# A change to a kernel

A Trainium2 kernel in Tile. Each change is traced through the code before it is run; then its result is given, and at the end why.

## The inputs

From the reference program:

~~~python
kernel_name = 'mk_gnn_resnorm_d1_gnn_r8_3df9fb'
_drawn_inputs = setup_inputs
def setup_inputs(seed: int=0):
    np.random.seed(seed)
    _w = jnp.asarray
    def _rec_inputs():
        import jax
        import jax.numpy as jnp
        _gk = jax.random.key(seed)
        x = -0.0006008 + 1.001 * jax.random.normal(jax.random.fold_in(_gk, 1), (6250, 128), jnp.float32)
        src = jax.random.randint(jax.random.fold_in(_gk, 2), (100000,), 0, 6250, jnp.int32)
        dst = jax.random.randint(jax.random.fold_in(_gk, 3), (100000,), 0, 6250, jnp.int32)
        _o = jnp.argsort(dst, stable=True)
        src = src[_o]
        dst = dst[_o]
        edge_attr_128 = 0.000167468 + 1.0002 * jax.random.normal(jax.random.fold_in(_gk, 11), (100000, 128), jnp.float32)
        return (x, src, dst, edge_attr_128)
    x, src, dst, edge_attr_128 = _rec_inputs()
    def _L0_gnn_setup():
        import jax, jax.numpy as jnp
        import numpy as np
        N_NODES = 2500
        N_EDGES = 40000
        D = 128
        LN_EPS = 1e-05
        key = jax.random.key(seed)
        k1, k2, k3, k4 = jax.random.split(key, 4)
        x = jax.random.normal(k1, (N_NODES, D), dtype=jnp.float32)
        edge_index = jax.random.randint(k2, (2, N_EDGES), 0, N_NODES, dtype=jnp.int64)
        edge_attr = jax.random.normal(k3, (N_EDGES, D), dtype=jnp.float32)
        W = jax.random.normal(k4, (3 * D, D), dtype=jnp.float32) / np.sqrt(3 * D)
        b = jnp.zeros((D,), dtype=jnp.float32)
        gamma = jnp.ones((D,), dtype=jnp.float32)
        beta = jnp.zeros((D,), dtype=jnp.float32)
        return {'x': x, 'edge_index': edge_index, 'edge_attr': edge_attr, 'W': W, 'b': b, 'gamma': gamma, 'beta': beta}
    _L0_gnn_all = _L0_gnn_setup()
    _L0_gnn_in = {k: v for k, v in _L0_gnn_all.items() if k in ('W', 'b', 'gamma', 'beta')}
    del _L0_gnn_all
    return {'x': x, 'src': src, 'dst': dst, 'edge_attr_128': edge_attr_128, 'L0_gnn_W': _L0_gnn_in['W'], 'L0_gnn_b': _L0_gnn_in['b'], 'L0_gnn_gamma': _L0_gnn_in['gamma'], 'L0_gnn_beta': _L0_gnn_in['beta']}
def setup_inputs(seed=0):
    import zlib
    import numpy as np
    out = dict(_drawn_inputs(seed))
    spreads = {'L0_gnn_b': (0.0, 0.1), 'L0_gnn_gamma': (1.0, 0.2), 'L0_gnn_beta': (0.0, 0.1)}
    factors = {}
    for name, (base, spread) in spreads.items():
        noise = np.random.default_rng([zlib.crc32(name.encode()), seed]).standard_normal(out[name].shape)
        drawn = base * np.exp(spread * noise) if base else spread * noise
        out[name] = jnp.asarray(drawn.astype(out[name].dtype))
    for name, factor in factors.items():
        out[name] = (out[name] * factor).astype(out[name].dtype)
    return out
~~~

## The kernel

This version passes the check below. Parts that the changes do not touch are left out, as marked.

~~~python
from contextlib import ExitStack
import concourse.bass as bass
import concourse.tile as tile
from concourse import mybir
from concourse._compat import with_exitstack
from concourse.masks import make_identity
F32 = mybir.dt.float32
BF16 = mybir.dt.bfloat16
F16 = mybir.dt.float16
I32 = mybir.dt.int32
AF = mybir.ActivationFunctionType
ALU = mybir.AluOpType
AX = mybir.AxisListType
P = 128
D = 128
LN_EPS = 1e-5
N = 6250
E = 100000
TILES = 782
LAST = E - (TILES - 1) * P
NB, BN = 50, 125
RUN = 8
NPAD = 6400
PT = 4
WN = 42
TABLES = [(0, 512), (0, 1536), (0, NPAD)]
PIECES = 196
TABLE_FROM = [0, 13, 45, PIECES]
HALF = PIECES // 2
BANKS = {"hp": 2, "sel": 3, "tr": 1}
# ... lines 31 to 40 stand in the diff
FN = 4
PG = 7
PG_AT = 192
XG = 4
ROW = 132
ACW = 130
MAGIC = 12582912.0
BIG = 1.0e4
TINY = 1.0e-12
def first_tiles():
    out = [0]
    for n, _, _, _ in SPLITS:
# ... lines 53 to 58 stand in the diff
    return t.unsqueeze(2).to_broadcast([t.shape[0], t.shape[1], n])
def row_bc(t, n):
    return t.unsqueeze(1).to_broadcast([t.shape[0], n, t.shape[1]])
def flat(t):
    return t.rearrange("p t d -> p (t d)")
def fast_path(ctx, tc, io, bad_d, found):
    nc = tc.nc
    first_tile = first_tiles()
    const = ctx.enter_context(tc.tile_pool(name="const", bufs=1))
    dram = ctx.enter_context(tc.tile_pool(name="dram", bufs=1, space=bass.MemoryType.DRAM))
    psum = ctx.enter_context(tc.tile_pool(name="psum", bufs=1, space=bass.MemoryType.PSUM))
    xb_d = [dram.tile([3, hi - lo, D], BF16, name=f"xb_d{k}") for k, (lo, hi) in enumerate(TABLES)]
    written = mybir.DependencyInfo(mybir.DependencyClass.Sync, mybir.DependencyReason.DATA)
    done = []
    def pe(i, cost=1):
# ... lines 74 to 81 stand in the diff
    early = ExitStack()
    setup = early.enter_context(tc.tile_pool(name="setup", bufs=1))
    proj_pool = early.enter_context(tc.tile_pool(name="proj", bufs=2))
    xT_of = {}
    def load_x(g, k):
        xT = proj_pool.tile([P, XG * P], F32, name="xT", bufs=3)
        n = min(XG * P, (NPAD, TABLES[1][1])[k] - g * XG * P)
        nc.sync.dma_start(xT[:, :n], io[("xT", "xN")[k]][:, g * XG * P:g * XG * P + n])
        xT_of[g, k] = xT
    n0 = SPLITS[0][3][0]
    b_bc = const.tile([P, D], F32, name="b_bc")
    gamma_bc = const.tile([P, D], F32, name="gamma_bc")
    beta_bc = const.tile([P, D], F32, name="beta_bc")
    w3 = const.tile([P, 3, D], F32, name="w3")
    w_in = io["W"].rearrange("(k p) d -> p k d", p=P)
    src_i = setup.tile([P, TILES], I32, name="src_i")
    dst_i = setup.tile([HALF, 2, PT * P], I32, name="dst_i")
    base_i = setup.tile([1, PIECES], I32, name="base_i")
    dst0_i = setup.tile([1, BY_PE, PT * P], I32, name="dst0_i")
    DG = 2
    held = {}
    def edge_feats(q):
        t0 = q * PT
        g = min(DG, PIECES - q)
        eT = edge.tile([P, DG * PT * P], F32, name="eT", bufs=3)
        for n in ([(0, g)] if q else [(i, 1) for i in range(g)]):
            c0, c1 = n[0] * PT * P, min((n[0] + n[1]) * PT * P, (TILES - t0) * P)
# ... lines 109 to 118 left out
    nc.scalar.dma_start(gamma_r, dram_ap(io["gamma"], 0, [[D, 1], [1, D]]))
    nc.sync.dma_start(src_i[:, :n0], io["srcT"][:, :n0])
    nc.scalar.dma_start(dst0_i, dram_ap(io["dstC"], 0, [[BY_PE * PT * P, 1], [PT * P, BY_PE],
# ... lines 122 to 133 left out
    def late_loads():
        nc.scalar.dma_start(w3[:, 0, :], w_in[:, 0, :])
        for t, v in ((b_bc, io["b"]), (beta_bc, io["beta"]), (gamma_bc, io["gamma"])):
            nc.scalar.dma_start(t, dram_ap(v, 0, [[0, P], [1, D]]))
# ... lines 138 to 148 left out
    beside_t = psum.tile([P, 512], F32, name="beside")
    beside, counts = beside_t[:, :PG_AT], beside_t[:, PG_AT:]
    iota_p, zero_p, at = beside[:, 0:P], beside[:, P:P + 1], beside[:, P + 8:P + 8 + NB]
    part = const.tile([P, 1], F32, name="part")
    before = const.tile([P, P], BF16, name="before")
# ... lines 154 to 157 left out
    minus_h = const.tile([P, P], BF16, name="minus_h")
    spare = const.tile([P, TMAX], F32, name="spare")
    part_w = const.tile([P, 1], F32, name="part_w")
    over_w = const.tile([P, 2], F32, name="over_w")
    def constants():
        nc.vector.tensor_copy(iota_p, iota_i)
        nc.vector.tensor_copy(iota_row, iota_i)
        nc.vector.tensor_copy(part, part_i)
        nc.vector.memset(zero_p, 0.0)
        nc.vector.tensor_scalar(over_w[:, 0:1], part, WN - 0.5, float(WN), op0=ALU.is_gt,
                                op1=ALU.mult)
        nc.vector.tensor_scalar(over_w[:, 1:2], part, 2 * WN - 0.5, float(WN), op0=ALU.is_gt,
                                op1=ALU.mult)
        nc.vector.tensor_scalar(before, iota_row, part, None, op0=ALU.is_gt)
        nc.vector.tensor_tensor(part_w, part, over_w[:, 0:1], op=ALU.subtract)
        nc.vector.tensor_tensor(part_w, part_w, over_w[:, 1:2], op=ALU.subtract)
        nc.vector.tensor_copy(ident_h, ident)
        nc.vector.tensor_scalar(minus_h, ident, -1.0, None, op0=ALU.mult)
    def more_constants():
        nc.vector.tensor_copy(ident_f16, ident)
        nc.vector.tensor_scalar(minus_f16, ident, -1.0, None, op0=ALU.mult)
        nc.vector.tensor_scalar(twice_f16, ident, 2.0, None, op0=ALU.mult)
    empty = const.tile([P, RUN, ROW], F32, name="empty")
    none = const.tile([P, 2], F32, name="none")
    nc.vector.memset(none[:, 0:1], 0.0)
    nc.vector.memset(none[:, 1:2], 200.0)
    def clean():
# ... lines 185 to 195 stand in the diff
    wmean = const.tile([P, 4], F32, name="wmean")
    w = const.tile([P, 3, D], F32, name="w")
    bias = const.tile([P, D], F32, name="bias")
    sgn_r = const.tile([1, D], BF16, name="sgn_r")
    def signs():
        nc.vector.tensor_scalar(gamma_r, gamma_r, 0.0, 2.0, op0=ALU.is_ge, op1=ALU.mult)
        nc.vector.tensor_scalar(sgn_r, gamma_r, -1.0, None, op0=ALU.add)
        spread = psum.tile([P, 512], F32, name="pa")[:, :D]
        nc.tensor.matmul(spread, ones_h[0:1, :], sgn_r, start=True, stop=True)
        nc.scalar.copy(sgn, spread)
    def weights(j0, j1):
        nc.vector.tensor_reduce(wsum[:, j0:j1], w3[:, j0:j1, :], axis=AX.X, op=ALU.add)
        nc.vector.tensor_scalar(wmean[:, j0:j1], wsum[:, j0:j1], 1.0 / D, None, op0=ALU.mult)
        for j in range(j0, j1):
            nc.vector.scalar_tensor_tensor(w[:, j, :], w3[:, j, :], wmean[:, j:j + 1], sgn,
                                           op0=ALU.subtract, op1=ALU.mult)
    def biases():
        nc.vector.tensor_reduce(wsum[:, 3:4], b_bc.unsqueeze(1), axis=AX.X, op=ALU.add)
        nc.vector.tensor_scalar(wmean[:, 3:4], wsum[:, 3:4], 1.0 / D, None, op0=ALU.mult)
        nc.vector.scalar_tensor_tensor(bias, b_bc, wmean[:, 3:4], sgn, op0=ALU.subtract,
                                       op1=ALU.mult)
    bkt = const.tile([P, TILES], F32, name="bkt")
    bkt_h = const.tile([P, TILES], BF16, name="bkt_h")
    sloc = const.tile([P, TILES], F32, name="sloc")
    src_f = setup.tile([P, TILES], F32, name="src_f")
    def source_blocks(t0, t1, part=None):
        c = slice(t0, t1)
# ... lines 223 to 234 left out
    def source_places(t0, t1, c):
# ... lines 236 to 238 left out
        for s, (_, k, _, _) in enumerate(SPLITS):
# ... lines 240 to 244 left out
        if t1 == TILES:
            for p0 in range(LAST, P, 32):
                nc.vector.memset(bkt_h[p0:p0 + 32, TILES - 1:TILES], 99.0)
# ... lines 248 to 262 left out
    def windows():
        nc.scalar.copy(flat(dst_f), flat(dst_i))
# ... lines 265 to 268 left out
        nc.gpsimd.dma_start(drel_d.rearrange("(p h) e -> p (h e)", h=2), flat(drel))
# ... lines 270 to 297 left out
    xa = tabs.tile([P, NB, 3 * D], BF16, name="xa")
    acc = tabs.tile([P, NB, ACW], F32, name="acc")
    n_proj = [-(-NB // XG), TABLES[1][1] // (XG * P)]
    n_banks = 0
    def store_part(xb_t, i):
        nc.sync.dma_start(dram_ap(xb_d[0], i * TABLES[0][1] * D, [[XG * D, P], [1, XG * D]]),
                          flat(xb_t[:, i]))
    def project(g, k):
# ... lines 306 to 309 left out
        name = ("sel", "sel", "tr", "sel")[n_banks % 4]
        n_banks += 1
        ps = psum.tile([P, XG, P], F32, name=name, bufs=BANKS[name])
        for j in range(m):
            nc.tensor.matmul(ps[:, j, :], xT[:, j * P:(j + 1) * P], w[:, min(k, 1), :],
                             start=j == 0, stop=j == m - 1, skip_group_check=True)
        yield
        full = ps[:, :m, :]
        if k == 0:
            o = [xa[:, t0:t0 + m, i * D:(i + 1) * D] for i in range(3)]
# ... lines 320 to 324 left out
        for i in range(2):
# ... lines 326 to 329 left out
            nc.tensor.matmul(full, minus_h, o[i], start=False, stop=True, skip_group_check=True)
            yield
        if g == 0 and k == 1:
# ... lines 333 to 335 left out
            nc.sync.dma_start(
                dram_ap(xb_d[1], 0, [[XG * D, P], [TABLES[1][1] * D, 3], [1, XG * D]]),
# ... lines 338 to 341 left out
        if k == 1:
            n0 = g * XG * P
            for (lo, hi), t in zip(TABLES[:2], xb_d):
                if lo <= n0 < hi:
                    nc.sync.dma_start(
                        dram_ap(t, (n0 - lo) * D, [[XG * D, P], [(hi - lo) * D, 3], [1, XG * D]]),
                        xb_t.rearrange("p i t d -> p i (t d)"))
        if k == 2:
            nc.sync.dma_start(
                dram_ap(xb_d[2], t0 * D, [[NB * D, P], [NPAD * D, 3], [1, m * D]]),
                xb_t[:, :, :m, :].rearrange("p i t d -> p i (t d)"))
        yield
    room = [const.tile([P, NB], F32, name=f"room{s}") for s in range(len(SPLITS))]
# ... lines 355 to 357 left out
    def places(s, t0, T):
        cap = SPLITS[s][1] * P
# ... lines 360 to 365 left out
        early = t0 < SPLITS[0][3][0] + SPLITS[0][3][1]
        parts = [(0, NB)] if early else [(0, NB // 2), (NB // 2, NB)]
        for b0, b1 in parts:
            nc.vector.tensor_tensor(oh_v[:, b0:b1, :], row_bc(bkt_h[:, t0:t0 + T], b1 - b0),
                                    col_bc(iota_p[:, b0:b1], T), op=ALU.is_equal)
            yield
        for b0, b1 in parts:
            nc.vector.tensor_tensor_scan(flat(sc_v[:, b0:b1, :]), flat(oh_v[:, b0:b1, :]),
                                         zero_p.to_broadcast([P, (b1 - b0) * T]),
                                         sc_v[:, b0 - 1, T - 1:T] if b0 else 0.0,
# ... lines 376 to 387 left out
        nc.vector.tensor_tensor(at, room[s], ps[:, 0:NB], op=ALU.add)
        nc.vector.tensor_tensor(room[s], room[s], ps[:, NB:2 * NB], op=ALU.add)
        nc.vector.tensor_tensor(at, at, end[:, :NB], op=ALU.subtract)
        for b0, b1 in parts:
            nc.vector.tensor_tensor(far_v[:, b0:b1, :], oh_v[:, b0:b1, :],
                                    col_bc(at[:, b0:b1], T), op=ALU.mult)
            if not early:
                nc.scalar.activation(flat(sc_v[:, b0:b1, :]), flat(sc_v[:, b0:b1, :]), AF.Square)
# ... lines 396 to 404 left out
        else:
# ... lines 406 to 411 left out
            for k, (wt, v, back) in enumerate(terms):
                for b in range(0, NB, PG):
# ... lines 414 to 417 left out
                    nc.tensor.matmul(sums[:, skip:c1 - c0], wt, row,
                                     start=(k == 0 and b == 0),
                                     stop=(k == len(terms) - 1 and b + PG >= NB),
                                     skip_group_check=True)
# ... lines 422 to 441 left out
    def check_early():
        n = place_pool.tile([P, NB], F32, name="n_edges")
        nc.vector.tensor_scalar(n, room[0], SPLITS[0][2] - 0.5, None, op0=ALU.is_gt)
        nc.vector.tensor_reduce(bad[:, 4:5], n.unsqueeze(1), axis=AX.X, op=ALU.max)
    def check_room(s):
        for s, r in [(s, room[s])]:
            _, k, f, _ = SPLITS[s]
# ... lines 449 to 465 left out
    HS, HG = 9, 3
    hs_of = [const.tile([P, HG * PT, ROW], F32, name=f"hs{i}") for i in range(HS // HG)]
    for h in hs_of:
        nc.gpsimd.memset(h[:, :, D:ROW], 0.0)
# ... lines 470 to 475 left out
    def edge_loads(q):
# ... lines 477 to 483 left out
        if q >= BY_PE:
            c1 = g * PT * P
            nc.sync.dma_start(
                db[:, :c1], dram_ap(drel_d, t0 * P, [[0, P], [1, c1]]))
# ... lines 488 to 499 left out
    def edge_hot(q):
# ... lines 501 to 505 left out
        if q < BY_PE:
            db = psum.tile([P, PT * P], F32, name="sel", bufs=BANKS["sel"])
# ... lines 508 to 511 left out
    def edges(s, q):
# ... lines 513 to 517 left out
        hp = psum.tile([P, PT, P], F32, name="hp", bufs=2)
        for j in range(m):
            at = slice(j * P, (j + 1) * P)
            pe(nc.tensor.matmul(hp[:, j, :], eT[:, at], w[:, 2, :], start=j == 0, stop=False,
                                skip_group_check=True), 4)
        for j in range(m):
            at = slice(j * P, (j + 1) * P)
            pe(nc.tensor.matmul(hp[:, j, :], oh[:3 * WN, at], win[:3 * WN, :],
                                start=False, stop=j == m - 1, skip_group_check=True))
        held["hp", q] = hp
    def evict(s, q):
        t0 = q * PT
        m = min(PT, TILES - t0)
        hs, hp = hs_all[q % HS], held.pop(("hp", q))
        if q % HG == 0:
            fill(q, HG)
        nc.scalar.copy(hs[:, :m, 0:D], hp[:, :m, :])
# ... lines 535 to 537 left out
    def scatters(n, tied):
        total, seen, at = sum(c for _, c in done), 0, []
        for i, c in done:
            seen += c
            while len(at) < n and seen * n >= (len(at) + 1) * total:
                at.append(i)
        done.clear()
        for k, (s, q, j) in enumerate(waiting[:n]):
            t = q * PT + j
            parts = P if t < TILES - 1 else LAST
            i = nc.gpsimd.indirect_dma_start(
                out=sorted_d[s][:, :],
                out_offset=bass.IndirectOffsetOnAxis(ap=place_i[:parts, t:t + 1], axis=0),
                in_=hs_all[q % HS][:parts, j, :], in_offset=None,
            )
            if tied:
                tc.add_manual_dep(i.ins, at[k].name, written, reason="rows behind products")
            tc.declare_no_dep(i.ins, group=f"scatter{s}", reason="rows of different edges")
            tc.add_to_no_dep_group(f"scatter{s}", i.ins)
            if q < EARLY:
                tc.declare_no_dep(i.ins, group="clear", reason="see check_early")
                tc.add_to_no_dep_group("early", i.ins)
        del waiting[:n]
    late = {}
    def open_late():
        early.close()
        late["blk"] = ctx.enter_context(tc.tile_pool(name="blk", bufs=2))
        late["fin"] = ctx.enter_context(tc.tile_pool(name="fin", bufs=2))
        late["turn"] = 0
        late["msg"] = [late["blk"].tile([P, KMAX, ACW], F32, name=f"msg{i}", bufs=1)
                       for i in range(MS)]
        for m in late["msg"]:
            nc.vector.memset(m[:, :, D:ACW], 1.0)
# ... lines 571 to 577 stand in the diff
    beta2 = const.tile([P, D], F32, name="beta2")
    rg = const.tile([P, D], F32, name="rg")
    def cuts():
        t = beta2
        nc.vector.tensor_tensor(g2, gamma_bc, sgn, op=ALU.mult)
        nc.vector.tensor_scalar(t, g2, 1.0e-30, None, op0=ALU.max)
        nc.vector.reciprocal(rg, t)
        nc.vector.tensor_tensor(t, rg, beta_bc, op=ALU.mult)
        nc.vector.tensor_scalar(t, t, -1.0, BIG, op0=ALU.mult, op1=ALU.min)
        nc.vector.tensor_scalar(cut, t, -BIG, None, op0=ALU.max)
        nc.vector.tensor_scalar(t, t, BIG, None, op0=ALU.is_ge)
        nc.vector.scalar_tensor_tensor(t, g2, TINY, t, op0=ALU.is_lt, op1=ALU.max)
        nc.vector.tensor_reduce(bad[:, 5:6], t.unsqueeze(1), axis=AX.X, op=ALU.max)
    AB = 4
    n_xs = -(-NB // AB)
    def acc_load(i):
        b0, m = i * AB, min(AB, NB - i * AB)
        nc.sync.dma_start(acc[:, b0:b0 + m, 0:D],
                          io["xblk"][:, b0 * D:(b0 + m) * D].rearrange("p (b d) -> p b d", d=D))
    def acc_scale(i0, i1):
        if i0 == 0:
            nc.vector.memset(acc[:, :, D:ACW], 0.0)
            late["rg"] = psum.tile([P, PT, P], F32, name="sel", bufs=BANKS["sel"])[:, 0, :]
            nc.vector.tensor_copy(late["rg"], rg)
        for i in range(i0, i1):
            b0, m = i * AB, min(AB, NB - i * AB)
# ... lines 604 to 627 stand in the diff
            self.ohe = blk.tile([P, KMAX, P], F32, name="ohe", bufs=4)
            nc.vector.tensor_tensor(self.ohe[:, :k, :],
                                    self.hl[:, :k, D:D + 1].to_broadcast([P, k, P]),
                                    row_bc(iota_p, k), op=ALU.is_equal)
        def turn(self):
            self.ohn = late["blk"].tile([P, KMAX, P], BF16, name="ohn", bufs=2)
            half = self.ohe.bitcast(BF16)
            for j0, m in [(0, self.k)]:
                tr = psum.tile([P, PT, P], F32, name="tr", bufs=BANKS["tr"]).bitcast(BF16)
                tr = tr.rearrange("p t (h d) -> p (t h) d", h=2)
                for j in range(m):
                    pe(nc.tensor.transpose(tr[:, j, :], half[:, j0 + j, 1::2], ident_h))
                self.tr = tr
        def turned(self):
            nc.scalar.copy(self.ohn[:, :self.k, :], self.tr[:, :self.k, :])
        def seed(self, g):
            j0, m = self.groups[g]
            self.sel[g] = psum.tile([P, PT, P], F32, name="sel", bufs=BANKS["sel"])
            nc.scalar.copy(self.sel[g][:, :m, :], self.hl[:, j0:j0 + m, 0:D])
        def pick(self, g):
            j0, m = self.groups[g]
            if g in self.sel:
                sel = self.sel[g]
            else:
                name = "hp" if (g + self.p * len(self.groups)) % 2 else "sel"
                sel = psum.tile([P, PT, P], F32, name=name, bufs=BANKS[name])
                nc.tensor.matmul(sel[:, :m, :], ident, self.hl[:, j0:j0 + m, 0:D], start=True,
# ... lines 655 to 665 stand in the diff
            sq = blk.tile([P, PT, P], F32, name="sq")
            for j in range(m):
                nc.scalar.activation(sq[:, j, :], self.sel[g][:, j, :], AF.Square,
                                     accum_out=ss[:, j:j + 1])
            std = blk.tile([P, PT], F32, name="std", bufs=4)
            nc.scalar.activation(std[:, :m], ss[:, :m], AF.Sqrt, bias=eps, scale=1.0 / D)
            self.std[g] = std
        def root(self, g):
            m = self.groups[g][1]
            self.rstd[g] = late["blk"].tile([P, PT], F32, name="rstd", bufs=4)
            nc.vector.reciprocal(self.rstd[g][:, :m], self.std[g][:, :m])
        def scale(self, g):
            j0, m = self.groups[g]
            rstd = self.rstd[g]
            for j in range(m):
                nc.vector.scalar_tensor_tensor(self.msg[:, j0 + j, 0:D], self.sel[g][:, j, :],
                                               rstd[:, j:j + 1], cut, op0=ALU.mult, op1=ALU.max)
        def sums(self, i=0):
            k = self.kp
# ... lines 685 to 694 stand in the diff
                                    op=ALU.add)
    beta_p = counts[:, 0:D]
    def beta_row():
        nc.vector.tensor_copy(beta_p, beta_bc)
# ... lines 699 to 714 stand in the diff
            nc.vector.tensor_tensor(self.ohe[:, :k, :],
                                    self.hl[:, :k, D:D + 1].to_broadcast([P, k, P]),
                                    row_bc(iota_p, k), op=ALU.is_equal)
        def turn(self):
            self.ohn = late["blk"].tile([P, KMAX, P], BF16, name="ohn", bufs=2)
            half = self.ohe.bitcast(BF16)
            tr = psum.tile([P, PT, P], F32, name="tr", bufs=BANKS["tr"]).bitcast(BF16)
            self.tr = tr.rearrange("p t (h d) -> p (t h) d", h=2)
            for j in range(self.k):
                nc.tensor.transpose(self.tr[:, j, :], half[:, j, 1::2], ident_h)
        def turned(self):
            nc.scalar.copy(self.ohn[:, :self.k, :], self.tr[:, :self.k, :])
        def seed(self, g, engine):
            j0, m = g * self.kp, self.kp
            name = "hp" if (self.p0 + g) % 4 == 3 else "sel"
            sel = psum.tile([P, PT, P], F32, name=name, bufs=BANKS[name])
            if engine is nc.scalar:
                nc.scalar.copy(sel[:, :m, :], self.hl[:, j0:j0 + m, 0:D])
            else:
                nc.tensor.matmul(sel[:, :m, :], ident, self.hl[:, j0:j0 + m, 0:D], start=True,
                                 stop=False, skip_group_check=True)
            self.sel[g] = sel
        def pick(self, g, engine=None):
            j0, m = g * self.kp, self.kp
# ... lines 739 to 749 stand in the diff
            for g in range(self.n):
                sq = blk.tile([P, PT, P], F32, name="sq")
                for j in range(self.kp):
                    jj = g * self.kp + j
                    nc.scalar.activation(sq[:, j, :], self.sel[g][:, j, :], AF.Square,
                                         accum_out=ss[:, jj:jj + 1])
            self.std = blk.tile([P, KMAX], F32, name="std8", bufs=3)
            nc.scalar.activation(self.std[:, :self.k], ss[:, :self.k], AF.Sqrt, bias=eps,
                                 scale=1.0 / D)
        def root(self):
            self.rstd = late["blk"].tile([P, KMAX], F32, name="rstd8", bufs=3)
            nc.vector.reciprocal(self.rstd[:, :self.k], self.std[:, :self.k])
            self.msg = late["msg"][late["turn"] % MS]
            late["turn"] += 1
        def scale(self, g):
            for j in range(self.kp):
                jj = g * self.kp + j
                nc.vector.scalar_tensor_tensor(self.msg[:, jj, 0:D], self.sel[g][:, j, :],
# ... lines 768 to 789 stand in the diff
            self.y = y[:, :m, :]
            engine.tensor_tensor(self.y, acc[:, b0:b0 + m, 0:D], row_bc(g2, m), op=ALU.mult)
        def stats(self):
            self.total = late["fin"].tile([P, FN], F32, name="total", bufs=4)
            for j in range(self.m):
                nc.vector.scalar_tensor_tensor(self.y[:, j, :], beta_p,
                                               acc[:, self.b0 + j, D:D + 1], self.y[:, j, :],
                                               op0=ALU.mult, op1=ALU.add,
                                               accum_out=self.total[:, j:j + 1])
        def var(self):
            fin = late["fin"]
            fsq = late["blk"].tile([P, PT, P], F32, name="sq")
            var = fin.tile([P, FN], F32, name="var", bufs=2)
            for j in range(self.m):
                nc.scalar.activation(fsq[:, j, :], self.y[:, j, :], AF.Square, scale=-float(D),
                                     bias=self.total[:, j:j + 1], accum_out=var[:, j:j + 1])
            self.fstd = fin.tile([P, FN], F32, name="fstd", bufs=3)
            nc.scalar.activation(self.fstd[:, :self.m], var[:, :self.m], AF.Sqrt, bias=eps,
                                 scale=1.0 / D ** 3)
        def norm(self):
            fin, m = late["fin"], self.m
            self.frstd = fin.tile([P, FN], F32, name="frstd", bufs=3)
            nc.vector.reciprocal(self.frstd[:, :m], self.fstd[:, :m])
            self.shift = fin.tile([P, FN], F32, name="shift", bufs=3)
            nc.vector.scalar_tensor_tensor(self.shift[:, :m], self.total[:, :m], -1.0 / D,
                                           self.frstd[:, :m], op0=ALU.mult, op1=ALU.mult)
        def end(self, last=None):
# ... lines 817 to 829 left out
            nc.sync.dma_start(io["out"][:, self.b0 * D:(self.b0 + m) * D], flat(y))
    n_split = len(SPLITS)
    def run(g, n=1):
        for _ in range(n):
# ... lines 834 to 836 left out
    for s in range(n_split):
        t = first_tile[s]
        for T in SPLITS[s][3]:
# ... lines 840 to 846 left out
    def warm_up(n):
        for _ in range(n):
            ps = psum.tile([P, PT, P], F32, name="hp", bufs=2)
            nc.tensor.matmul(flat(ps), ones_h, row_bc(ones_h, PT), start=True, stop=True)
# ... lines 851 to 899 left out
    for n, (want, g, T, s) in enumerate(pieces):
# ... lines 901 to 919 left out
    for s in range(n_split - 1):
        n = 0 if SPLITS[s][1] > 2 else TWINS if s == n_split - 2 else NB // 4
# ... lines 922 to 949 left out
    def work(n):
        nonlocal n_steps
        for _ in range(n):
# ... lines 953 to 975 left out
    def clear_pairs(s, n):
        for p0 in range(cleared[s], min(cleared[s] + n, NB // 2)):
            i = clear(s, p0, 1, nc.sync)
# ... lines 979 to 981 left out
            cleared[s] = p0 + 1
    ahead = 3
    for s, (n_tiles, _, _, _) in enumerate(SPLITS):
        p0, p1 = first_tile[s] // PT, -(-first_tile[s + 1] // PT)
        slots = p1 - p0
        for i in range(slots):
            q = p0 + i
# ... lines 989 to 1028 left out
    units = [Unit(sum(sizes[:i]), n) for i, n in enumerate(sizes)]
    n = len(units)
    late["turn"] = len(pairs)
    def at(i):
        return 0 <= i < n
    def tail(i):
        u = lambda j: units[i + j]
        if at(i - 1):
            u(-1).root()
            u(-1).scale(0)
        if at(i):
            u(0).pick(0)
        if at(i - 1) and u(-1).n > 1:
            u(-1).scale(1)
        if at(i):
            if u(0).n > 1:
                u(0).pick(1, nc.scalar if i <= 3 else None)
        if at(i + 2):
            u(2).ones()
            if at(i + 4):
                u(4).load()
        if at(i - 3):
            u(-3).var()
        if at(i + 1):
            u(1).turn()
        if at(i):
            u(0).square()
        if at(i + 1):
            u(1).turned()
# ... lines 1058 to 1064 stand in the diff
        if at(i - 3):
            u(-3).norm()
            u(-3).end()
    n_tail = 4 * (len(pairs) - 1) + LEAD + 4
    work(n_tail - n_steps)
    for i in range(3):
        units[i].load()
    work(3)
    units[0].ones()
    units[3].load()
    work(1)
    units[0].turn()
    work(1)
    units[0].turned()
    work(1)
    units[0].pick(0, nc.scalar)
    units[1].ones()
    work(2)
    units[1].turn()
    units[0].square()
    work(n_tail + 11 - n_steps)
    assert not steps_at and not others and all(cleared[s] == NB // 2 for s in cleared)
    units[2].ones()
    units[4].load()
    units[1].turned()
    for i in range(1, n - 1):
        tail(i)
    tc.no_sync_barrier()
    tc.mark_branch_hint_location("general", "LikelyTaken", engines=(
        mybir.EngineType.PE, mybir.EngineType.DVE, mybir.EngineType.Activation,
        mybir.EngineType.Pool, mybir.EngineType.SP))
    a, b, c, d = units[-4:]
    assert c.n == d.n == 1
    c.root()
    c.scale(0)
    d.pick(0)
    d.square()
    a.var()
    c.sums(0)
    d.root()
# ... lines 1105 to 1116 stand in the diff
    c.stats()
    c.var()
    for u in (b, d, c):
        u.norm()
        u.end(nc.scalar if u is d else nc.vector)
    order.close()
@with_exitstack
def gnn_resnorm_kernel(ctx, tc, io):
    nc = tc.nc
    keep = ctx.enter_context(tc.tile_pool(name="keep", bufs=1))
    bad_t = keep.tile([1, 1], I32, name="bad_t")
    with ExitStack() as inner:
        found = []
        fast_path(inner, tc, io, bad_t, found)
    with tc.If(found[0] > 0, preferred_fallthrough_block=True, label="general"):
        with ExitStack() as inner:
            general_path(inner, tc, io)
G_CHUNK = 16
G_GROUP = 4
G_NODES = 8
def general_path(ctx, tc, io):
    nc = tc.nc
    src, dst, ea = io["src"], io["dst"], io["ea"]
    n_rows = -(-(N + P) // P) * P
    zrows = n_rows // P
    const = ctx.enter_context(tc.tile_pool(name="g_const", bufs=1))
    dram = ctx.enter_context(tc.tile_pool(name="g_dram", bufs=1, space=bass.MemoryType.DRAM))
    psum = ctx.enter_context(tc.tile_pool(name="g_psum", bufs=2, space=bass.MemoryType.PSUM))
    xa_d = dram.tile([N, D], F32, name="g_xa_d")
    xb_d = dram.tile([N, D], F32, name="g_xb_d")
    tables = [dram.tile([n_rows, D], F32, name=f"g_acc{k}") for k in range(G_GROUP)]
    groups = [(b0, min(G_NODES, NB - b0)) for b0 in range(0, NB, G_NODES)]
    def by_block(t, b0, n):
        return dram_ap(t, b0 * D, [[NB * D, BN], [D, n], [1, D]])
    x_sb = const.tile([P, NB, D], F32, name="g_x_sb")
    nc.sync.dma_start(flat(x_sb), io["xblk"])
# ... lines 1153 to 1161 left out
    for t, v in ((b_bc, io["b"]), (gamma_bc, io["gamma"]), (beta_bc, io["beta"])):
        nc.scalar.dma_start(t, dram_ap(v, 0, [[0, P], [1, D]]))
# ... lines 1164 to 1167 left out
    before = const.tile([P, P], F32, name="g_before")
    nc.vector.tensor_scalar(before, kmm, 0.0, None, op0=ALU.is_ge)
# ... lines 1170 to 1173 left out
    with tc.tile_pool(name="g_node", bufs=2) as node:
# ... lines 1175 to 1178 left out
        for b0, n in groups:
            xa = node.tile([P, G_NODES, D], F32, name="g_xa")
            xb = node.tile([P, G_NODES, D], F32, name="g_xb")
            for j in range(n):
                pt = psum.tile([P, G_GROUP, D], F32, name="g_pt")
                nc.tensor.transpose(pt[:, 0, :BN], x_sb[:BN, b0 + j, :], ident[:BN, :BN])
                xT = node.tile([P, D], F32, name="g_xT")
                nc.scalar.copy(xT[:, :BN], pt[:, 0, :BN])
                ph = psum.tile([P, G_GROUP, D], F32, name="g_ph")
                nc.tensor.matmul(ph[:BN, 0:2, :], xT[:, :BN], wn, start=True, stop=True)
                nc.vector.tensor_tensor(xa[:BN, j, :], ph[:BN, 0, :], b_bc[:BN], op=ALU.add)
                nc.scalar.copy(xb[:BN, j, :], ph[:BN, 1, :])
            for t, o in ((xa, xa_d), (xb, xb_d)):
                nc.sync.dma_start(by_block(o, b0, n), t[:BN, :n, :])
# ... lines 1193 to 1196 left out
        parts = P if n else E - e0
        chunks.append((e0, parts, max(n, 1)))
        e0 += parts * max(n, 1)
    def rows_ap(t, row0, parts, per_part, row):
        return dram_ap(t, row0 * row, [[per_part * row, parts], [1, per_part * row]])
    with tc.tile_pool(name="g_load", bufs=2) as load, tc.tile_pool(name="g_work", bufs=2) as work:
        for e0, parts, n in chunks:
            et = load.tile([P, G_CHUNK, D], F32, name="g_et")
            nc.sync.dma_start(flat(et[:parts, :n, :]), rows_ap(ea, e0, parts, n, D))
# ... lines 1206 to 1210 left out
            nc.sync.dma_start(srow[:parts, :parts * n],
                              dram_ap(src, e0, [[0, parts], [1, parts * n]]))
# ... lines 1213 to 1218 left out
            for j0 in range(0, n, G_GROUP):
                m = min(G_GROUP, n - j0)
                ga = work.tile([P, G_GROUP, D], F32, name="g_ga")
                gb = work.tile([P, G_GROUP, D], F32, name="g_gb")
                for t, tab, ix in ((ga, xa_d, si), (gb, xb_d, di)):
                    for j in range(m):
                        nc.gpsimd.indirect_dma_start(
                            out=t[:parts, j, :], out_offset=None, in_=tab[:, :],
                            in_offset=bass.IndirectOffsetOnAxis(
                                ap=ix[:parts, j0 + j:j0 + j + 1], axis=0),
# ... lines 1229 to 1231 left out
                for j in range(m):
                    nc.vector.scalar_tensor_tensor(
                        same[:parts, j, :parts], srow_t[:, j0 + j, :],
                        sf[:parts, j0 + j:j0 + j + 1], before[:parts, :parts],
# ... lines 1236 to 1238 left out
                nc.vector.scalar_tensor_tensor(
                    first[:parts, :m], count[:parts, :m], 1.5, soff[:parts, j0:j0 + m],
# ... lines 1241 to 1245 left out
                pt = psum.tile([P, G_GROUP, D], F32, name="g_pt")
                for j in range(m):
                    nc.tensor.transpose(pt[:, j, :parts], et[:parts, j0 + j, :],
# ... lines 1249 to 1251 left out
                ph = psum.tile([P, G_GROUP, D], F32, name="g_ph")
# ... lines 1253 to 1278 left out
                msg = work.tile([P, G_GROUP, D], F32, name="g_msg")
                nc.scalar.activation(msg[:parts, :m, :], z[:parts, :m, :], AF.Relu)
                pm = psum.tile([P, G_GROUP, D], F32, name="g_pm")
                for j in range(m):
                    nc.tensor.matmul(pm[:parts, j, :], same[:parts, j, :parts], msg[:parts, j, :],
# ... lines 1284 to 1292 left out
    with tc.tile_pool(name="g_fin", bufs=2) as fin:
        for b0, n in groups:
            accs = []
            for k, t in enumerate(tables):
                a = fin.tile([P, G_NODES, D], F32, name=f"g_a{k}")
                (nc.sync, nc.scalar)[k % 2].dma_start(a[:BN, :n, :], by_block(t, b0, n))
                accs.append(a[:BN, :n, :])
            a0 = accs[0]
            for a in accs[1:] + [x_sb[:BN, b0:b0 + n, :]]:
# ... lines 1302 to 1315 left out
            nc.sync.dma_start(io["out"][:BN, b0 * D:(b0 + n) * D], flat(y[:BN, :n, :]))
# ... lines 1317 to 1350 left out
~~~

## The check

Each version is built for the chip and then run in the instruction-level simulator with its race detector on. The run must end, and the outputs must be finite and agree with the reference within bounds. A version can fail by a data race, a semaphore race, a deadlock, NaN or inf, wrong values, a read of memory that it has not written, or a refusal by the build. The simulator fills memory that was never written with NaN and refuses most reads of bytes that still belong to an earlier tile. Tile gives a tile its slot at its first write; tiles of one tag take their slots in the order in which the code first writes them, while other ready work may be reordered; a deadlock over slots is found when the kernel is built.

## Change 1, to the kernel above

~~~diff
--- before.py
+++ after.py
@@ -31,10 +31,11 @@
 SPLITS = [(168, 4, 320, [12, 24, 44, 44, 44]),
           (124, 3, 192, [42, 42, 40]),
           (124, 3, 192, [42, 42, 40]),
-          (124, 3, 192, [42, 42, 40]),
           (80, 2, 128, [40, 40]),
           (80, 2, 128, [40, 40]),
-          (82, 2, 128, [42, 40])]
+          (80, 2, 128, [40, 40]),
+          (68, 2, 128, [34, 34]),
+          (58, 1.5, 96, [30, 28])]
 EARLY = 19
 TMAX = 44
 BY_PE = 4
@@ -53,6 +54,12 @@
         out.append(out[-1] + n)
     assert out[-1] == TILES
     return out
+def pair_rows(s):
+    return int(2 * SPLITS[s][1]) * P
+def shares(kp, j):
+    if j % 2 == 0 and j == kp - 1:
+        return [(h, slice(h * P // 2, (h + 1) * P // 2)) for h in range(2)]
+    return [(j % 2, slice(0, P))]
 def dram_ap(t, offset, ap):
     return bass.AP(tensor=t.tensor, offset=t.offset + offset, ap=ap)
 def col_bc(t, n):
@@ -74,8 +81,8 @@
         done.append((i.ins, cost))
         return i
     drel_d = dram.tile([PIECES, PT * P], BF16, name="drel_d")
-    sorted_d = [dram.tile([NB * k * P + n * P, ROW], F32, name=f"sorted{s}")
-                for s, (n, k, _, _) in enumerate(SPLITS)]
+    sorted_d = [dram.tile([NB // 2 * pair_rows(s) + n * P, ROW], F32, name=f"sorted{s}")
+                for s, (n, _, _, _) in enumerate(SPLITS)]
     tabs = ctx.enter_context(tc.tile_pool(name="tabs", bufs=1))
     place_pool = ctx.enter_context(tc.tile_pool(name="place", bufs=1))
     edge = ctx.enter_context(tc.tile_pool(name="edge", bufs=2))
@@ -185,11 +192,11 @@
         nc.scalar.copy(flat(empty), none[:, 0:1].to_broadcast([P, RUN * ROW]))
         nc.scalar.copy(empty[:, :, D], none[:, 1:2].to_broadcast([P, RUN]))
     def clear(s, p0, n, queue):
-        _, k, f, _ = SPLITS[s]
-        parts = 2 * (k * P - f) // RUN
+        f, rows = SPLITS[s][2], pair_rows(s)
+        parts = (rows - 2 * f) // RUN
         return queue.dma_start(
-            dram_ap(sorted_d[s], 2 * (p0 * k * P + f) * ROW,
-                    [[RUN * ROW, parts], [2 * k * P * ROW, n], [1, RUN * ROW]]),
+            dram_ap(sorted_d[s], (p0 * rows + 2 * f) * ROW,
+                    [[RUN * ROW, parts], [rows * ROW, n], [1, RUN * ROW]]),
             row_bc(flat(empty[:parts, :, :]), n))
     sgn = const.tile([P, D], F32, name="sgn")
     wsum = const.tile([P, 4], F32, name="wsum")
@@ -571,7 +578,7 @@
         for _ in range(BANKS["sel"]):
             sel = psum.tile([P, PT, P], F32, name="sel", bufs=BANKS["sel"])
             nc.tensor.matmul(flat(sel), ones_h, row_bc(ones_h, PT), start=True, stop=True)
-    KMAX = 2 * max(k for _, k, _, _ in SPLITS)
+    KMAX = int(2 * max(k for _, k, _, _ in SPLITS))
     MS = 2
     cut = const.tile([P, D], F32, name="cut")
     g2 = const.tile([P, D], F32, name="g2")
@@ -604,24 +611,30 @@
             nc.vector.tensor_tensor(acc[:, b0:b0 + m, 0:D], acc[:, b0:b0 + m, 0:D],
                                     row_bc(late["rg"], m), op=ALU.mult)
     loaded = {}
+    def load_rows(s, p, rows):
+        k, at = pair_rows(s) // P, p * pair_rows(s) * ROW
+        m = k // 2 * 2
+        nc.sync.dma_start(flat(rows[:, :m, :]),
+                          dram_ap(sorted_d[s], at, [[m * ROW, P], [1, m * ROW]]))
+        if m < k:
+            for h, c in shares(k, m):
+                nc.sync.dma_start(rows[c, m, :],
+                                  dram_ap(sorted_d[s], at + (m * P + h) * ROW,
+                                          [[2 * ROW, P // 2], [1, ROW]]))
     def load_pairs(s, p, n):
-        k = 2 * SPLITS[s][1]
+        k = pair_rows(s) // P
         rows = late["blk"].tile([P, KMAX, ROW], F32, name="hl", bufs=4)
         for i in range(n):
-            nc.sync.dma_start(flat(rows[:, i * k:(i + 1) * k, :]),
-                              dram_ap(sorted_d[s], (p + i) * k * P * ROW,
-                                      [[k * ROW, P], [1, k * ROW]]))
+            load_rows(s, p + i, rows[:, i * k:(i + 1) * k, :])
         loaded[s, p] = rows
     class Pairs:
         def __init__(self, turn, s, p, n):
-            self.s, self.p, self.n, self.kp = s, p, n, 2 * SPLITS[s][1]
+            self.s, self.p, self.n, self.kp = s, p, n, pair_rows(s) // P
             self.k = n * self.kp
             self.msg = late["msg"][turn % MS]
             m = -(-self.k // -(-self.k // PT))
             self.groups = [(j0, min(m, self.k - j0)) for j0 in range(0, self.k, m)]
             self.sel, self.std, self.rstd = {}, {}, {}
-        def block(self, j):
-            return 2 * (self.p + j // self.kp) + j % 2
         def ones(self):
             blk, k = late["blk"], self.k
             self.hl = loaded.pop((self.s, self.p))
@@ -655,11 +668,12 @@
                                  stop=False, skip_group_check=True)
                 self.sel[g] = sel
             for j in range(m):
-                b = self.block(j0 + j)
-                for i in range(3):
-                    pe(nc.tensor.matmul(sel[:, j, :], self.ohn[:, j0 + j, :],
-                                        xa[:, b, i * D:(i + 1) * D], start=False,
-                                        stop=j == m - 1 and i == 2, skip_group_check=True))
+                p, jj = self.p + (j0 + j) // self.kp, (j0 + j) % self.kp
+                for h, c in shares(self.kp, jj):
+                    for i in range(3):
+                        pe(nc.tensor.matmul(sel[c, j, :], self.ohn[:, j0 + j, c],
+                                            xa[:, 2 * p + h, i * D:(i + 1) * D], start=False,
+                                            stop=j == m - 1 and i == 2, skip_group_check=True))
         def square(self, g):
             blk, m = late["blk"], self.groups[g][1]
             ss = blk.tile([P, PT], F32, name="ss", bufs=4)
@@ -685,10 +699,11 @@
             pa_t = psum.tile([P, 512], F32, name="pa")
             self.pa = pa_t[:, :2 * ACW].rearrange("p (h d) -> p h d", h=2)
             for h in range(2):
-                for j in range(h, k, 2):
-                    pe(nc.tensor.matmul(self.pa[:, h, :], self.ohe[:, i * k + j, :],
-                                        self.msg[:, i * k + j, :],
-                                        start=(j == h), stop=(j == k - 2 + h)), 4)
+                parts = [(j, c) for j in range(k) for g, c in shares(k, j) if g == h]
+                for j, c in parts:
+                    pe(nc.tensor.matmul(self.pa[:, h, :], self.ohe[c, i * k + j, :],
+                                        self.msg[c, i * k + j, :],
+                                        start=(j == h), stop=(j == parts[-1][0])), 4)
         def add(self, i=0):
             b = 2 * (self.p + i)
             nc.vector.tensor_tensor(acc[:, b:b + 2, :], acc[:, b:b + 2, :], self.pa,
@@ -699,16 +714,14 @@
     class Unit:
         def __init__(self, p0, n):
             self.p0, self.n, self.s = p0, n, len(SPLITS) - 1
-            self.kp = 2 * SPLITS[self.s][1]
+            self.kp = pair_rows(self.s) // P
             self.k, self.b0, self.m = n * self.kp, 2 * p0, 2 * n
             self.sel = {}
         def load(self):
             self.hl = late["blk"].tile([P, KMAX, ROW], F32, name="hl", bufs=4)
             for i in range(self.n):
                 j0 = i * self.kp
-                nc.sync.dma_start(flat(self.hl[:, j0:j0 + self.kp, :]),
-                                  dram_ap(sorted_d[self.s], (self.p0 + i) * self.kp * P * ROW,
-                                          [[self.kp * ROW, P], [1, self.kp * ROW]]))
+                load_rows(self.s, self.p0 + i, self.hl[:, j0:j0 + self.kp, :])
         def ones(self):
             k = self.k
             self.ohe = late["blk"].tile([P, KMAX, P], F32, name="ohe", bufs=4)
@@ -739,11 +752,12 @@
             self.seed(g, engine)
             sel = self.sel[g]
             for j in range(m):
-                b = 2 * (self.p0 + g) + j % 2
-                for i in range(3):
-                    nc.tensor.matmul(sel[:, j, :], self.ohn[:, j0 + j, :],
-                                     xa[:, b, i * D:(i + 1) * D], start=False,
-                                     stop=j == m - 1 and i == 2, skip_group_check=True)
+                for h, c in shares(m, j):
+                    for i in range(3):
+                        nc.tensor.matmul(sel[c, j, :], self.ohn[:, j0 + j, c],
+                                         xa[:, 2 * (self.p0 + g) + h, i * D:(i + 1) * D],
+                                         start=False, stop=j == m - 1 and i == 2,
+                                         skip_group_check=True)
         def square(self):
             blk = late["blk"]
             ss = blk.tile([P, KMAX], F32, name="ss8", bufs=3)
@@ -768,22 +782,20 @@
                                                self.rstd[:, jj:jj + 1], cut, op0=ALU.mult,
                                                op1=ALU.max)
         def sums(self, g):
-            if (self.p0 + g) % 2:
-                pa_t = psum.tile([P, PT, P], F32, name="hp", bufs=BANKS["hp"])
-                pa = flat(pa_t)
-            else:
-                pa = psum.tile([P, 512], F32, name="pa")
-            pa = pa[:, :2 * ACW].rearrange("p (h d) -> p h d", h=2)
+            if g == 0:
+                one = psum.tile([P, 512], F32, name="pa")
+                two = flat(psum.tile([P, PT, P], F32, name="hp", bufs=BANKS["hp"]))
+                self.pa = [t[:, :self.n * ACW].rearrange("p (g d) -> p g d", g=self.n)
+                           for t in (one, two)]
             for h in range(2):
-                for j in range(h, self.kp, 2):
+                parts = [(j, c) for j in range(self.kp) for i, c in shares(self.kp, j) if i == h]
+                for j, c in parts:
                     jj = g * self.kp + j
-                    nc.tensor.matmul(pa[:, h, :], self.ohe[:, jj, :], self.msg[:, jj, :],
-                                     start=(j == h), stop=(j == self.kp - 2 + h))
-            self.pa = {**getattr(self, "pa", {}), g: pa}
-        def add(self, g):
-            b = self.b0 + 2 * g
-            nc.vector.tensor_tensor(acc[:, b:b + 2, :], acc[:, b:b + 2, :], self.pa[g],
-                                    op=ALU.add)
+                    nc.tensor.matmul(self.pa[h][:, g, :], self.ohe[c, jj, :], self.msg[c, jj, :],
+                                     start=(j == h), stop=(j == parts[-1][0]))
+        def add(self, h):
+            b = acc[:, self.b0 + h:self.b0 + self.m:2, :]
+            nc.vector.tensor_tensor(b, b, self.pa[h], op=ALU.add)
         def begin(self, engine):
             b0, m = self.b0, self.m
             y = late["fin"].tile([P, FN, D], F32, name="y", bufs=4)
@@ -1058,7 +1070,8 @@
         if at(i - 1):
             for g in range(u(-1).n):
                 u(-1).sums(g)
-                u(-1).add(g)
+            for h in range(2):
+                u(-1).add(h)
             u(-1).begin(nc.gpsimd)
         if at(i - 2):
             u(-2).stats()
@@ -1105,12 +1118,14 @@
     d.scale(0)
     d.sums(0)
     c.add(0)
+    c.add(1)
     c.begin(nc.gpsimd)
     a.norm()
     a.end()
     b.stats()
     b.var()
     d.add(0)
+    d.add(1)
     d.begin(nc.vector)
     d.stats()
     d.var()
~~~

### Trace

1. The hunks, in order.
- SPLITS: eight splits in place of seven; the last is `(58, 1.5, 96, [30, 28])`. Touches `sorted_d`, `room`, `places`, `check_room`, `cleared`.
- `pair_rows`, `shares`: new helpers for rows per pair and partition halves.
- `sorted_d`: size now from `pair_rows`.
- `clear`: offsets and `parts` from `pair_rows`; reads `empty`.
- `KMAX`: cast to int.
- `load_rows`, `load_pairs`, `Pairs.__init__`: loads into tag `hl`; an odd last tile comes as two 64-partition DMAs.
- `Pairs.pick`, `Pairs.sums`: loops over `shares`; tags `sel`, `hp`, `pa`.
- `Unit.__init__`, `load`: `kp` is 3.
- `Unit.pick`: matmuls onto `sel[c, j, :]`.
- `Unit.sums`, `add`: two PSUM tiles, `pa` and `hp`, one per half; strided add into `acc`.
- `tail` and the epilogue: `add` after all `sums`, twice per unit.

2. Counts. Tiles: 168+124+124+80+80+80+68+58 = 782 = TILES. Each chunk list sums to its split (30+28 = 58, 34+34 = 68), and none exceeds TMAX = 44. First tiles are 0, 168, 292, 416, 496, 576, 656, 724, all divisible by PT = 4. In pieces they are 42, 73, 104, 124, 144, 164, 181. `pair_rows` gives 1024, 768, 768, 512 four times, then 384. KMAX stays 8. The counts agree.

3. Does 1.5 reach a shape or an offset? `cap = SPLITS[s][1] * P` becomes 192.0 in `places`, and `check_room` unpacks `k`. The lines that use them are left out, as are the lines that size `sizes` and schedule eight splits.

4. `clear` for s = 7: parts = (384 − 192)/8 = 24. The write covers rows p0·384+192 to p0·384+383, the upper half of each pair. For s = 6, parts = (512 − 256)/8 = 32, equal to the old formula. Pair 24 of s = 7 ends at row 9599, below 25·384 + 58·128. Rows 0–191 of a pair must come from the scatter, that is 96 edges per block. The last split holds 57·128+32 = 7328 edges, about 147 per block with a spread near 12. That is four spreads above 96 and nearly four below 192, so reading an unwritten row is unlikely.

5. `load_rows` for k = 3: m = 2, at = p·384·ROW. Partition q takes rows 2q and 2q+1, so tile 0 holds even rows and tile 1 odd rows up to 255. This matches the old `j % 2` parity. For tile 2, h = 0 gives partitions 0–63 rows 256, 258 … 382, and h = 1 gives partitions 64–127 rows 257 … 383. All 128 partitions of `hl[:, 2, :]` are written before `ones` reads them. For even k, m = k and the DMA equals the old one.

6. `shares` for even kp: j = kp−1 is odd, so it always returns `(j % 2, slice(0, P))`. In `Pairs.pick` the block is 2p + jj % 2, the same as the old `block`, since kp is even. In `Pairs.sums`, `parts[-1][0]` is k−2+h. `Pairs` covers splits up to `n_split - 1` exclusive, with kp of 8, 6 or 4. That code emits the same instructions as before.

7. `Unit.pick`, kp = 3. For j = 2 the stationary operand is `ohn[:, j0+2, c]`, 128×64, and the output is `sel[c, 2, :]` at partition 0 or 64. The Trainium skill, "TensorE: Matmul & The Clock Gate", states that the output's start partition is the column tile, with 0, 32, 64 and 96 allowed, so this is legal. All these matmuls use the full 128 rows, so no row tiles differ.

8. Do the written-bits let the `start=False` matmuls add? With the PE seed, `start=True` writes `sel[:, :3, :]`, 384 columns on all partitions, so the bits are set. With the ScalarE seed (`units[0].pick(0, nc.scalar)`, `pick(1, nc.scalar if i <= 3 ...)`), columns 0–383 need bits left set by the bank's last matmul user. Earlier users of `sel` and `hp` write 3 or 4 tiles from column 0.

9. The new `two` tile in `hp` sets only n·130 columns after clearing the bank. Can a ScalarE seed land on it? A seed uses `hp` when (p0+g) % 4 == 3. With units of two pairs, scalar seeds fall on pairs 0, 3, 5 and 7, so pairs 3 and 7 are in `hp`.
- tail(1): `pick(1)` for pair 3 comes before `u(-1).sums`, so no `two` tile has used its slot yet. Call it slot A.
- `two` of unit 0 takes B. In tail(2), pairs 4 and 5 use `sel`, and `two` of unit 1 is written after `scale` frees A.
- tail(3): suppose that pair 7 takes a slot last used by a `two` tile.

10. Step 9 followed through. For g = 0, h = 1, `start=True` clears the bank and sets columns 0–129. For g = 1, `start=(j == h)` is true again, clears the whole bank on all quadrants and sets only columns 130–259. The Trainium skill, "PSUM — Partial Sum Buffer", states that ScalarE writes leave the bits alone and that a matmul without `first_mm` overwrites where the bit is clear. Pair 7's seed would then be overwritten in columns 0–129 and 260–383, giving finite wrong values. This needs p0 = 6 and n = 2 at i = 3. `sizes` is left out. FN = 4, the `n > 1` tests and `c.n == d.n == 1` allow n up to 2, and 25 pairs fit two-pair units followed by singles. In the passing code, `hp` users in the tail also set only part of a bank: h = 1's start left columns 130–259 set. That code served pair 7 the same way if p0 = 6, and it passes. So either p0 at i = 3 is odd, or the printed lines miss something. Starting with p0 = 1, 3, 5 at i = 1, 2, 3, scalar seeds fall on pairs 2, 4 and 6, all in `sel`. 25 − 2 = 23 is odd, so a third single unit exists, which suits a single first unit. The conflict resolves in favour of `sel`, and the suspicion closes on `% 4 == 3`.

11. `Unit.sums`. For h = 0, parts are (0, all) and (2, 0–63). For h = 1, parts are (1, all) and (2, 64–127). Bank `one` receives a 128-row matmul, then a 64-row matmul from row tile 0. Bank `two` receives a 128-row matmul, then a 64-row matmul from row tile 64. The PSUM page warns of collisions between different row tiles of one tiling mode in one bank. The two 64-row tiles go to different banks, and each bank sees only one of them. The neighbour of the tile-64 matmul in bank `two` is a full-array matmul, which is a different mode and overlaps its rows. g = 1's start clears the bits of g = 0's finished group, and the data stays.

12. `add(h)`: `acc[:, b0+h:b0+m:2, :]` has shape [128, n, 130], the same as `self.pa[h]`. Block b0+2g+h receives group g, half h. One PSUM input is legal on VectorE. `begin` follows both adds.

13. Slots. `hp` has 2. In `tail`, `scale` frees unit i−1's `sel` before `sums`, so unit i's pick and `two` fit. In the epilogue `d.sums(0)` precedes `c.add(0)`. d's `one` needs the single `pa` slot, freed by `c.add(0)`. That add depends only on c's sums but is written after `d.scale(0)`, which needs only d's `sel`. d is pair 24 and c is pair 23. c's `sel` is in `hp` and is freed by `c.scale`. d's `sel` is in `sel`. The two `two` tiles then take both `hp` slots. No cycle forms: `d.sums` waits on TensorE while VectorE reaches `c.add(0)`.

14. Weighing. No printed line gives a certain fault. The possible ones, in order met, are a refusal of the float `cap` at build, a bank conflict for the 64-row matmuls, and cleared bits under a ScalarE seed. The riskiest new access is `self.pa[h][:, g, :]` from row tile 64, closed by `for t in (one, two)`, which gives each half its own bank. The forecast is a pass.

Verdict before the run: it passes the check (chance of passing: 60 in 100).

### Result

The version passed the check. It also gave the right result on a Trainium2 chip.

## Why change 1 passed

A near version failed with a data race:

~~~text
PsumBankConflict: PSUM bank conflict (core 0): PE WRITE(pa_16700) and the earlier PE WRITE(pa_16700) both use PSUM bank 3, partitions 0-31, and nothing orders them: the earlier instruction is PE instruction #10907 and engine PE is only synchronized with PE instructions through #10845. PSUM collision: two Tensor Engine matmuls from different row tiles (stationary operands at SBUF partitions 0 and 64, tiling mode 64x128) write the same PSUM bank quadrant (partitions 0-127 and 0-127) without ordering. The PE array runs different row tiles of one tiling mode concurrently; on trn2 this is NRT error 1004 (PSUM_COLLISION) at 4 or more fp32 columns per matmul and silently wrong sums at 1-2 columns.
[cut]
~~~

From that version to this one (the hunks that bear on the fault; 3 others are left out):

~~~diff
--- before.py
+++ after.py
@@ -30,9 +30,10 @@
 BANKS = {"hp": 2, "sel": 3, "tr": 1}
 SPLITS = [(168, 4, 320, [12, 24, 44, 44, 44]),
-          (172, 4, 320, [43, 43, 43, 43]),
           (124, 3, 192, [42, 42, 40]),
           (124, 3, 192, [42, 42, 40]),
           (80, 2, 128, [40, 40]),
-          (56, 1.5, 96, [28, 28]),
+          (80, 2, 128, [40, 40]),
+          (80, 2, 128, [40, 40]),
+          (68, 2, 128, [34, 34]),
           (58, 1.5, 96, [30, 28])]
 EARLY = 19
@@ -782,21 +783,18 @@
                                                op1=ALU.max)
         def sums(self, g):
-            if (self.p0 + g) % 2:
-                pa_t = psum.tile([P, PT, P], F32, name="hp", bufs=BANKS["hp"])
-                pa = flat(pa_t)
-            else:
-                pa = psum.tile([P, 512], F32, name="pa")
-            pa = pa[:, :2 * ACW].rearrange("p (h d) -> p h d", h=2)
+            if g == 0:
+                one = psum.tile([P, 512], F32, name="pa")
+                two = flat(psum.tile([P, PT, P], F32, name="hp", bufs=BANKS["hp"]))
+                self.pa = [t[:, :self.n * ACW].rearrange("p (g d) -> p g d", g=self.n)
+                           for t in (one, two)]
             for h in range(2):
                 parts = [(j, c) for j in range(self.kp) for i, c in shares(self.kp, j) if i == h]
                 for j, c in parts:
                     jj = g * self.kp + j
-                    nc.tensor.matmul(pa[:, h, :], self.ohe[c, jj, :], self.msg[c, jj, :],
+                    nc.tensor.matmul(self.pa[h][:, g, :], self.ohe[c, jj, :], self.msg[c, jj, :],
                                      start=(j == h), stop=(j == parts[-1][0]))
-            self.pa = {**getattr(self, "pa", {}), g: pa}
-        def add(self, g):
-            b = self.b0 + 2 * g
-            nc.vector.tensor_tensor(acc[:, b:b + 2, :], acc[:, b:b + 2, :], self.pa[g],
-                                    op=ALU.add)
+        def add(self, h):
+            b = acc[:, self.b0 + h:self.b0 + self.m:2, :]
+            nc.vector.tensor_tensor(b, b, self.pa[h], op=ALU.add)
         def begin(self, engine):
             b0, m = self.b0, self.m
~~~

The risk was the new half tile. For kp = 3, `shares` splits tile 2 into partitions 0–63 and 64–127, so `sums` issues two 64-row matmuls from row tiles 0 and 64.

The message states the rule: matmuls from different row tiles of one tiling mode run concurrently and must not write one bank quadrant unordered. The Trainium skill, "PSUM — Partial Sum Buffer", agrees.

In the near version both halves went to `pa[:, h, :]`, 260 columns of one bank, in two places:
- `Unit.sums`.
- `Pairs.sums`, because `(56, 1.5, 96, [28, 28])` was not the last split.

The message names only `pa_16700`, with stationary operands at partitions 0 and 64. `Pairs.sums` is likely the pair met first. A version with only one place changed was not run.

In the passing version, `for t in (one, two)` gives h = 0 the `pa` bank and h = 1 an `hp` bank, so each bank sees one 64-row tile.

`Pairs.sums` still writes both halves into one `pa`. SPLITS protects it: 1.5 stands only in the last split, which `Unit` serves. Every other kp is 8, 6 or 4, and for those `shares` returns only `slice(0, P)`.

The trace in hindsight. The forecast was right. Step 11 decided it; step 6's even kp closed `Pairs.sums`.

Step 8, "write 3 or 4 tiles from column 0", is false: the last edge piece has 782 − 780 = 2 tiles in `hp`.

Step 9, "pairs 0, 3, 5 and 7", is false: `units[0]` gets only `pick(0, nc.scalar)` before `square()`, so it holds one pair. With two-pair units after it, the seeds are pairs 0, 2, 4 and 6, all in `sel`. Step 10 reached this by a guess about the left-out `sizes`.

Steps 3 and 6 rested on left-out lines. The result settles the float `cap`, and shows no overwritten ScalarE seed in the simulator or in the chip run.

To carry over. When a change splits a matmul's contraction into partition halves, list the PSUM bank each half writes at every call site that can receive the odd shape, and check that halves from different row tiles of one tiling mode do not write one bank quadrant unordered.
